# PSUM bank layout of the attention layer: output-accumulator bank, score-ring banks and the accumulator's zeroing

A Trainium2 kernel in raw Bass, reviewed for correctness before it was run.

## The reference

~~~python
import numpy as np
import jax
import jax.numpy as jnp
def _softmax(x, axis=-1):
    return jax.nn.softmax(x, axis=axis)
def _gelu(x):
    return jax.nn.gelu(x, approximate=True)
def _silu(x):
    return jax.nn.silu(x)
def _sigmoid(x):
    return jax.nn.sigmoid(x)
def _layernorm(x, axis=-1, eps=1e-05):
    m = jnp.mean(x, axis=axis, keepdims=True)
    v = jnp.var(x, axis=axis, keepdims=True)
    return (x - m) / jnp.sqrt(v + eps)
def _scatter_add(tgt, idx, src, axis=0):
    return tgt.at[idx].add(src)
def _segment_sum(src, seg, n):
    return jax.ops.segment_sum(src, seg, n)
kernel_name = 'mk_macaron_d2_jaxref_r8_792da3'
def setup_inputs(seed: int=0):
    np.random.seed(seed)
    _w = jnp.asarray
    def _L0_attn_setup():
        import jax, jax.numpy as jnp
        import numpy as np
        B, T, D = (2, 256, 128)
        N_HEADS = 16
        HEAD_DIM = D // N_HEADS
        key = jax.random.key(seed)
        ks = jax.random.split(key, 5)
        s = 0.02
        return {'x': jax.random.normal(ks[0], (B, T, D), jnp.float32), 'wq': jax.random.normal(ks[1], (D, D), jnp.float32) * s, 'wk': jax.random.normal(ks[2], (D, D), jnp.float32) * s, 'wv': jax.random.normal(ks[3], (D, D), jnp.float32) * s, 'wo': jax.random.normal(ks[4], (D, D), jnp.float32) * s, 'bo': jnp.zeros((D,), jnp.float32)}
    _L0_attn_in = _L0_attn_setup()
    def _L0_ffn_setup():
        import jax, jax.numpy as jnp
        import numpy as np
        LN_EPS = 1e-12
        key = jax.random.key(seed)
        ks = jax.random.split(key, 8)
        B, S, H, I, E = (4, 256, 128, 512, 8)
        sH = 1.0 / np.sqrt(H)
        sI = 1.0 / np.sqrt(I)
        return {'hidden_states': jax.random.normal(ks[0], (B, S, H), dtype=jnp.float32), 'Wr': jax.random.uniform(ks[1], (E, H), jnp.float32, -sH, sH), 'W1': jax.random.uniform(ks[2], (E, H, I), jnp.float32, -sH, sH), 'b1': jax.random.uniform(ks[3], (E, I), jnp.float32, -sH, sH), 'Wo': jax.random.uniform(ks[4], (I, H), jnp.float32, -sI, sI), 'bo': jax.random.uniform(ks[5], (H,), jnp.float32, -sI, sI), 'gamma': jnp.ones((H,), jnp.float32), 'beta': jnp.zeros((H,), jnp.float32)}
    _L0_ffn_in = _L0_ffn_setup()
    def _L1_attn_setup():
        import jax, jax.numpy as jnp
        import numpy as np
        import math
        N_EMBD = 128
        N_HEAD = 16
        N_LAYER = 12
        key = jax.random.key(seed)
        kx, kw, kb = jax.random.split(key, 3)
        B, T, C = (4, 256, N_EMBD)
        x = jax.random.normal(kx, (B, T, C), dtype=jnp.float32)
        bound = 1.0 / math.sqrt(C)
        W = jax.random.uniform(kw, (3 * C, C), minval=-bound, maxval=bound, dtype=jnp.float32)
        W = W * (1.0 / math.sqrt(N_LAYER * 2))
        b = jax.random.uniform(kb, (3 * C,), minval=-bound, maxval=bound, dtype=jnp.float32)
        return {'x': x, 'W': W, 'b': b}
    _L1_attn_in = _L1_attn_setup()
    def _L1_ffn_setup():
        import jax, jax.numpy as jnp
        import numpy as np
        EPS = 1e-05
        def _quantize(W):
            gamma = jnp.mean(jnp.abs(W))
            return jnp.clip(jnp.round(W / (gamma + EPS)), -1.0, 1.0)
        key = jax.random.key(seed)
        k_x, k_w1, k_b1, k_w2, k_b2 = jax.random.split(key, 5)
        n_embd = 128
        d_ff = 4 * n_embd
        B, S = (4, 512)
        bound1 = 1.0 / np.sqrt(n_embd)
        bound2 = 1.0 / np.sqrt(d_ff)
        x = jax.random.normal(k_x, (B, S, n_embd), dtype=jnp.float32)
        W1 = jax.random.uniform(k_w1, (d_ff, n_embd), jnp.float32, -bound1, bound1)
        b1 = jax.random.uniform(k_b1, (d_ff,), jnp.float32, -bound1, bound1)
        W2 = jax.random.uniform(k_w2, (n_embd, d_ff), jnp.float32, -bound2, bound2)
        b2 = jax.random.uniform(k_b2, (n_embd,), jnp.float32, -bound2, bound2)
        return {'x': x, 'W1': W1, 'b1': b1, 'W2': W2, 'b2': b2}
    _L1_ffn_in = _L1_ffn_setup()
    _d = {'L0_attn_x': _L0_attn_in['x'], 'L0_attn_wq': _L0_attn_in['wq'], 'L0_attn_wk': _L0_attn_in['wk'], 'L0_attn_wv': _L0_attn_in['wv'], 'L0_attn_wo': _L0_attn_in['wo'], 'L0_attn_bo': _L0_attn_in['bo'], 'L0_ffn_Wr': _L0_ffn_in['Wr'], 'L0_ffn_W1': _L0_ffn_in['W1'], 'L0_ffn_b1': _L0_ffn_in['b1'], 'L0_ffn_Wo': _L0_ffn_in['Wo'], 'L0_ffn_bo': _L0_ffn_in['bo'], 'L0_ffn_gamma': _L0_ffn_in['gamma'], 'L0_ffn_beta': _L0_ffn_in['beta'], 'L1_attn_W': _L1_attn_in['W'], 'L1_attn_b': _L1_attn_in['b'], 'L1_ffn_W1': _L1_ffn_in['W1'], 'L1_ffn_b1': _L1_ffn_in['b1'], 'L1_ffn_W2': _L1_ffn_in['W2'], 'L1_ffn_b2': _L1_ffn_in['b2']}
    _x0 = _d['L0_attn_x']
    _d['L0_attn_x'] = jax.random.normal(jax.random.fold_in(jax.random.key(seed), 1), (1, 2048, 128), dtype=_x0.dtype)
    del _x0
    return _d
def reference(L0_attn_x, L0_attn_wq, L0_attn_wk, L0_attn_wv, L0_attn_wo, L0_attn_bo, L0_ffn_Wr, L0_ffn_W1, L0_ffn_b1, L0_ffn_Wo, L0_ffn_bo, L0_ffn_gamma, L0_ffn_beta, L1_attn_W, L1_attn_b, L1_ffn_W1, L1_ffn_b1, L1_ffn_W2, L1_ffn_b2):
    def _L0_attn_ref(x, wq, wk, wv, wo, bo):
        import jax, jax.numpy as jnp
        import numpy as np
        B, T, D = (2, 256, 128)
        N_HEADS = 16
        HEAD_DIM = D // N_HEADS
        b, t, _ = x.shape
        def split_heads(y):
            return y.reshape(b, t, N_HEADS, HEAD_DIM).transpose(0, 2, 1, 3)
        q = split_heads(x @ wq)
        k = split_heads(x @ wk)
        v = split_heads(x @ wv)
        scores = jnp.einsum('bhqd,bhkd->bhqk', q, k)
        causal = jnp.tril(jnp.ones((t, t), bool))
        scores = jnp.where(causal, scores, -jnp.inf)
        attn = jax.nn.softmax(scores / np.sqrt(HEAD_DIM).astype(np.float32), axis=-1)
        ctx = jnp.einsum('bhqk,bhkd->bhqd', attn, v)
        ctx = ctx.transpose(0, 2, 1, 3).reshape(b, t, D)
        return ctx @ wo + bo
    def _L0_ffn_ref(hidden_states, Wr, W1, b1, Wo, bo, gamma, beta):
        import jax, jax.numpy as jnp
        import numpy as np
        LN_EPS = 1e-12
        B, S, H = hidden_states.shape
        E = Wr.shape[0]
        x = hidden_states.reshape(-1, H)
        router_logits = x @ Wr.T
        expert_idx = jnp.argmax(jax.nn.softmax(router_logits, axis=-1), axis=-1)
        inter = jnp.zeros((x.shape[0], W1.shape[2]), dtype=x.dtype)
        for e in range(E):
            mask = (expert_idx == e)[:, None].astype(x.dtype)
            inter = inter + mask * jax.nn.gelu(x @ W1[e] + b1[e], approximate=False)
        y = inter @ Wo + bo + x
        mu = jnp.mean(y, axis=-1, keepdims=True)
        var = jnp.mean(jnp.square(y - mu), axis=-1, keepdims=True)
        out = (y - mu) * jax.lax.rsqrt(var + LN_EPS) * gamma + beta
        return out.reshape(B, S, H)
    def _L1_attn_ref(x, W, b):
        import jax, jax.numpy as jnp
        import numpy as np
        import math
        N_EMBD = 128
        N_HEAD = 16
        N_LAYER = 12
        B, T, C = x.shape
        H = N_HEAD
        D = C // H
        qkv = jnp.einsum('btc,oc->bto', x, W) + b
        q, k, v = jnp.split(qkv, 3, axis=-1)
        q = q.reshape(B, T, H, D).transpose(0, 2, 1, 3)
        k = k.reshape(B, T, H, D).transpose(0, 2, 1, 3)
        v = v.reshape(B, T, H, D).transpose(0, 2, 1, 3)
        att = jnp.einsum('bhtd,bhsd->bhts', q, k) / math.sqrt(D)
        causal = jnp.tril(jnp.ones((T, T), dtype=bool))
        att = jnp.where(causal, att, -jnp.inf)
        att = jax.nn.softmax(att, axis=-1)
        y = jnp.einsum('bhts,bhsd->bhtd', att, v)
        return y.transpose(0, 2, 1, 3).reshape(B, T, C)
    def _L1_ffn_ref(x, W1, b1, W2, b2):
        import jax, jax.numpy as jnp
        import numpy as np
        EPS = 1e-05
        def _quantize(W):
            gamma = jnp.mean(jnp.abs(W))
            return jnp.clip(jnp.round(W / (gamma + EPS)), -1.0, 1.0)
        Wq1 = _quantize(W1)
        Wq2 = _quantize(W2)
        h = jax.nn.relu(jnp.einsum('bsd,fd->bsf', x, Wq1) + b1)
        out = jnp.einsum('bsf,df->bsd', h, Wq2) + b2
        return out
    x = L0_attn_x
    x = x + 0.5 * _L0_ffn_ref(_layernorm(x, axis=-1), L0_ffn_Wr, L0_ffn_W1, L0_ffn_b1, L0_ffn_Wo, L0_ffn_bo, L0_ffn_gamma, L0_ffn_beta)
    x = x + _L0_attn_ref(_layernorm(x, axis=-1), L0_attn_wq, L0_attn_wk, L0_attn_wv, L0_attn_wo, L0_attn_bo)
    x = x + 0.5 * _L0_ffn_ref(_layernorm(x, axis=-1), L0_ffn_Wr, L0_ffn_W1, L0_ffn_b1, L0_ffn_Wo, L0_ffn_bo, L0_ffn_gamma, L0_ffn_beta)
    x = x + 0.5 * _L1_ffn_ref(_layernorm(x, axis=-1), L1_ffn_W1, L1_ffn_b1, L1_ffn_W2, L1_ffn_b2)
    x = x + _L1_attn_ref(_layernorm(x, axis=-1), L1_attn_W, L1_attn_b)
    x = x + 0.5 * _L1_ffn_ref(_layernorm(x, axis=-1), L1_ffn_W1, L1_ffn_b1, L1_ffn_W2, L1_ffn_b2)
    return x
_drawn_inputs = setup_inputs
def setup_inputs(seed=0):
    import zlib
    import numpy as np
    out = dict(_drawn_inputs(seed))
    spreads = {'L0_attn_bo': (0.0, 0.1), 'L0_ffn_gamma': (1.0, 0.2), 'L0_ffn_beta': (0.0, 0.1)}
    factors = {'L0_attn_wq': 8.0,
     'L0_attn_wk': 8.0,
     'L0_attn_wv': 8.0,
     'L0_attn_wo': 8.0,
     'L0_ffn_b1': 5.837,
     'L0_ffn_bo': 3.652,
     'L1_attn_W': 64.0,
     'L1_attn_b': 64.0,
     'L1_ffn_b1': 8.0,
     'L1_ffn_b2': 192.801}
    for name, (base, spread) in spreads.items():
        noise = np.random.default_rng([zlib.crc32(name.encode()), seed]).standard_normal(out[name].shape)
        drawn = base * np.exp(spread * noise) if base else spread * noise
        out[name] = jnp.asarray(drawn.astype(out[name].dtype))
    for name, factor in factors.items():
        out[name] = (out[name] * factor).astype(out[name].dtype)
    return out
~~~

## The kernel before

This version passed the check below.

Parts that the change does not touch are left out, as marked.

~~~python
import itertools
from contextlib import ExitStack
import concourse.bass as bass
from concourse import mybir
F32 = mybir.dt.float32
BF16 = mybir.dt.bfloat16
F16 = mybir.dt.float16
I32 = mybir.dt.int32
ALU = mybir.AluOpType
ACT = mybir.ActivationFunctionType
AX = mybir.AxisListType
P = 128
T = 2048
D = 128
NB = T // P
CH = 512
NCH = T // CH
BPC = CH // P
H = 16
DH = D // H
G = 4
NG = H // G
SCALE = float(DH) ** -0.5
E = 8
HID = 512
HT = HID // P
X_SCALE = 4096.0
NEG = -1.0e30
NPART = 3
DENSE = 1
TILES = 20
TGROUPS = TILES // BPC
assert TILES >= (NCH - DENSE) * BPC + E - 1
TERMS = 3
HIGH_ROWS, LOW_ROW = (slice(0, 3, 2), slice(0, 2)), (1, 2)
STORES = 4
SLOT = 32
COLS = P // SLOT
MAX_ROW = TERMS
MAX_PARTS = 2
MAX_UNIT = 16384.0
VW = 32
# ... lines 43 to 55 left out
def macaron_layers(nc, x_in, wq, wk, wv, wo, bo, wr, w1, b1, wo2, bo2, gamma, beta,
# ... lines 57 to 60 left out
    def sb(name, shape, dt=F32):
        if name not in buffers:
            buffers[name] = stack.enter_context(nc.sbuf_tensor(name, shape, dt))
        return buffers[name]
    def sem(name):
        names[0] += 1
        return stack.enter_context(nc.semaphore(f"{name}_{names[0]}"))
    with stack:
        blk = stack.enter_context(nc.Block())
        psum = stack.enter_context(nc.psum_tensor("psum", [P, 8, CH], F32))
# ... lines 71 to 114 left out
        slot_dram = [nc.dram_tensor(f"{n}_rows", [H, DH, TERMS + 1, T], F16, kind="Internal").ap() for n in ("q", "k")]
        region_dram = nc.dram_tensor("expert_regions", [E * T, D], F32, kind="Internal").ap()
        sorted_dram = nc.dram_tensor("sorted_rows", [TILES * P, D], F32, kind="Internal").ap()
# ... lines 118 to 169 left out
        class Norms:
# ... lines 171 to 175 left out
            def begin(self, dve, own, scratch, chunk):
                if self.arrived and chunk in self.arrived:
                    rows = slice(chunk * BPC, (chunk + 1) * BPC)
                    dve.wait_ge(self.arrived[chunk], 16 * BPC)
                    own.wait()
# ... lines 181 to 189 left out
            PIECES = 6
# ... lines 191 to 281 left out
        def expert_layer(first, order, given, norms, next_norms, released=None, following=None):
# ... lines 283 to 289 left out
            AHEAD_E, NX = 3, 4
# ... lines 291 to 293 left out
            MASK_BANKS, DOWN_BANK, PREP_BANK = 4, 6, 7
# ... lines 295 to 302 left out
            if first:
# ... lines 304 to 306 left out
                N_LATER = 16
# ... lines 308 to 339 left out
                rest_rows_stored = sem("rest_rows_stored")
            if first:
                def row(ap):
                    return bass.AP(tensor=ap.tensor, offset=ap.offset, ap=[[0, P], [1, ap.shape[0]]])
                @blk.sync
                def _(sp):
# ... lines 346 to 374 left out
                    for half in range(2):
                        rows = slice(half * E * T // 2, (half + 1) * E * T // 2)
                        sp.dma_start(region_dram[rows, :].rearrange("(p r) d -> p (r d)", p=P),
                                     zeros).then_inc(rest_rows_stored, 16)
# ... lines 379 to 382 left out
            def _(pe):
# ... lines 384 to 390 left out
                def logits(n):
                    pe.wait_ge(xnt_ready, n + 1)
                    if first and n == 0:
                        pe.wait_ge(weights_on_dve, 2)
                    for i in range(BPC):
# ... lines 396 to 415 left out
                def expert(k):
                    n, e = divmod(k, E)
                    pe.wait_ge(xmask_ready, k + 1)
                    if first and n == 0:
                        pe.wait_ge(w1_split, e + 1)
                    for t in range(HT):
# ... lines 422 to 428 left out
                def biases(n):
                    pe.wait_ge(oht_ready, n + 1)
                    if first and n == 0:
                        pe.wait_ge(b1_moved, 16 * NPART)
                    for t in range(HT):
                        pe.matmul(psum[:, t, :], b1_parts[0:NPART * E, t * P:(t + 1) * P], onehot_t[:, n % 2, :],
                                  start=False, stop=True).then_inc(experts_done, 1)
                def down(n):
                    pe.wait_ge(gelu_done, HT * (n + 1))
                    if n >= 1:
                        pe.wait_ge(y_ready, n)
                    if first and n == 0:
                        pe.wait_ge(later_loaded, 16 * N_LATER)
                    if first and n == 2:
                        pe.wait_ge(tern_copied, 1)
                    for i in range(BPC):
# ... lines 445 to 486 left out
                if released:
                    pe.wait_ge(*released)
                if first:
                    weights_max()
                else:
# ... lines 492 to 496 left out
                for n in range(NCH):
                    for e in range(E):
# ... lines 499 to 508 left out
                        if e == 3 and n + 1 < NCH:
                            choices(n + 1)
                        if first and (n, e) == (1, 5):
                            other_weights_a()
                        if first and (n, e) == (2, 6):
                            other_weights_b()
                        if first and (n, e) in ((3, 0), (3, 2)):
                            qk_scales(e // 2)
                        if following and (n, e) == (3, 5):
                            pe.wait_ge(mask_ready, NCH * E)
                            following.transposes(pe, 0)
                        if following and (n, e) == (3, 6):
                            if first:
                                pe.wait_ge(qk_scaled, 1)
                            following.queries_keys(pe, 0)
# ... lines 524 to 566 left out
            def _(pool):
                if first:
                    pool.memset(ident[:, :], 0.0).then_inc(masks_zeroed, 1)
                    pool.memset(ident_bf[:, :], 0.0).then_inc(masks_zeroed, 1)
# ... lines 571 to 611 left out
            def _(dve):
# ... lines 613 to 621 left out
                def choose(n):
# ... lines 623 to 630 left out
                    own.wait()
                    if first and n == 0:
                        dve.wait_ge(masks_done, 5)
                    rank_b = rank[:, :].rearrange("p (a e) -> p a e", a=1).broadcast_to([P, BPC, E])
# ... lines 635 to 737 left out
                def qk_scales(part):
# ... lines 739 to 753 left out
                    else:
# ... lines 755 to 774 left out
                        dve.tensor_scalar(bias_cols[:, 0:2], bias_cols[:, 0:2], qk_scale[:, 1:2], None,
                                          ALU.mult).then_inc(qk_scaled, 1)
                if first:
                    dve.wait_ge(x_loaded[0], 16)
                if given < 1:
                    normalise(0)
                if first:
                    scale_of_w1()
                else:
                    rest_of_x(0)
                    choose(0)
                for k in range(NCH * E):
                    n, e = divmod(k, E)
                    if first and n == 0:
                        split_w1(e)
                    dve.wait_ge(mask_ready, k + 1)
# ... lines 791 to 796 left out
                    if e == 1 and given <= n + 1 < NCH:
                        if first and n == 0:
                            dve.wait_ge(x_loaded[1], 16)
                        normalise(n + 1)
# ... lines 801 to 808 left out
                    if e == 7 and n >= 1:
                        next_norm(n - 1)
                    if first and (n, e) == (0, 3):
                        split_b1()
                    if first and (n, e) == (0, 7):
                        other_weights_a()
                    if first and (n, e) == (1, 7):
                        other_weights_b()
                    if first and (n, e) == (2, 7):
                        other_weights_c()
                        qk_scales(0)
                    if first and n == 3 and e in (2, 4):
                        qk_scales(e // 2)
                finish(NCH - 1)
            return y_ready, NCH
        def sorting_expert_layer(dense, batches, norms, next_norms, features, released):
            s1, s2 = NormScratch("norm"), NormScratch("norm_out")
            XBUFS, AHEAD_E, NX = 3, 3, 4
            sorted_chunks = [c for batch in batches for c in batch]
            late = sorted_chunks[-1]
            SORTED = len(sorted_chunks) * BPC
            place_in = {c: n * BPC for n, c in enumerate(sorted_chunks + [dense])}
            turned_cols = {c: slice(n * CH, (n + 1) * CH) for n, c in enumerate([dense] + sorted_chunks)}
            dense_rows = slice(dense * BPC, (dense + 1) * BPC)
            dense_at = place_in[dense]
            x_parts = parts[:, 0:2 * XBUFS * CH].rearrange("p (n r t) -> p n r t", n=XBUFS, r=2)
# ... lines 835 to 860 left out
            MASK_BANKS, T_BANKS, SPARE_BANK, DOWN_BANK, PREP_BANK = 4, 4, 5, 6, 7
            BATCH_BANK = DOWN_BANK
# ... lines 863 to 873 left out
            LANDED, STORED = 16 * BPC, 16 * BPC + 16
# ... lines 875 to 880 left out
            TURN_ORDER = [dense] + sorted_chunks
            DENSE_LOGITS, FIRST_LOGITS, LATE_LOGITS = 1, 2, 3
            def slots_of_group(n):
                c = dense if n == 0 else sorted_chunks[(n - 1) % len(sorted_chunks)]
                return c * BPC, (c + 1) * BPC
            count_psum, first_psum, back_psum = (psum[0:E, DOWN_BANK, 0:1], psum[0:E, DOWN_BANK, 1:2],
# ... lines 887 to 892 left out
            def _(pe):
# ... lines 894 to 907 left out
                def ranks(n, bank):
                    pe.wait_ge(chosen, n + 2)
                    lo, count = place_in[batches[n][0]], len(batches[n]) * BPC
                    out = psum[:, bank, 0:count * E].rearrange("p (b e) -> p b e", e=E)
                    pe.matmul(out, ones_bf[:, :], blocks_of(region_rows[:, :], count), start=True, stop=False)
# ... lines 913 to 926 left out
                def mask_of(e):
                    if e >= 2:
                        pe.wait_ge(mask_ready, e - 1)
                    elif e == 1:
                        pe.wait_ge(turned_out, len(TURN_ORDER) - 1)
                    for i in range(BPC):
                        last = pe.matmul(psum[:, MASK_BANKS + e % 2, i * P:(i + 1) * P],
# ... lines 934 to 1087 left out
            def _(pool):
                def join(n):
                    lo, hi = slots_of_group(n + 1)
                    pool.wait_ge(group_moved[n], LANDED)
                    if n >= len(sorted_chunks):
                        pool.wait_ge(y_normed, n - len(sorted_chunks) + 1)
                    pool.tensor_tensor(x_plus[:, lo:hi, :], x_sorted[:, n * BPC:(n + 1) * BPC, :], bcast_blocks(bo2_bc, BPC),
                                       ALU.add).then_inc(joined, 1)
# ... lines 1096 to 1100 left out
                def add_beta(c):
                    rows = slice(c * BPC, (c + 1) * BPC)
                    norms.wait(pool, c)
                    pool.tensor_tensor(x_res[:, rows, :], x_res[:, rows, :], bcast_blocks(beta_half, BPC),
# ... lines 1105 to 1120 left out
                for n in range(TGROUPS):
                    scale(n)
                    if n + len(sorted_chunks) < TGROUPS:
                        join(n + len(sorted_chunks))
                next_norms.wait(pool, dense)
                pool.tensor_tensor(x_plus[:, dense_rows, :], x_res[:, dense_rows, :], bcast_blocks(fb2_half, BPC),
# ... lines 1127 to 1138 left out
            def _(dve):
# ... lines 1140 to 1163 left out
                def places(n, bank):
                    lo, count = place_in[batches[n][0]], len(batches[n]) * BPC
                    blocks = slice(lo, lo + count)
                    dve.wait_ge(ranks_done, n + 1)
                    own(dve.tensor_tensor(tied[:, 0:count, :], psum[:, bank, 0:count * E].rearrange("p (b e) -> p b e", e=E),
# ... lines 1169 to 1179 left out
                def table(step):
                    if step == 0:
                        dve.wait_ge(placed, len(batches))
                        dve.sem_inc(table_step, 1)
                        return
# ... lines 1185 to 1230 left out
                def finish(n):
# ... lines 1232 to 1239 left out
                    if n == 1:
                        dve.wait_ge(scattered, 16 * SORTED)
                    if n > len(sorted_chunks):
                        dve.wait_ge(group_moved[n - 1 - len(sorted_chunks)], STORED)
                    for b in range(lo, hi):
                        apply = norm_apply(dve, s2, xn, x_plus, b)
# ... lines 1246 to 1476 left out
        HALF = NG // 2
        STEPS = [(g, c) for c in range(NCH) for g in range(HALF)] + \
                [(g, c) for c in reversed(range(NCH)) for g in range(HALF, NG)]
        AHEAD = 2
        SLACK = 3
        UNIT_FIXED, QUAD_FIXED = 100, 500
# ... lines 1483 to 1501 left out
        def units_beside_quads():
            deadlines, quad_cost, unit_cost = [], [0], [0]
            for n, s in enumerate(STEPS):
                if n >= AHEAD:
                    for u in max_units_of(s):
                        unit_cost.append(unit_cost[-1] + banks_of_unit(u) * UNIT_FIXED + columns_of_unit(u))
                    deadlines.append((len(quad_cost) - 1 - SLACK, len(unit_cost) - 1))
                for q in quads_of(s):
                    quad_cost.append(quad_cost[-1] + QUAD_FIXED + columns_of_quad(q))
            counts, done = [], 0
            for t in range(len(quad_cost) - 1):
                pace = max([(unit_cost[u] - unit_cost[done]) / (quad_cost[q] - quad_cost[t]) for q, u in deadlines
                            if q > t], default=0)
                target = unit_cost[done] + pace * (quad_cost[t + 1] - quad_cost[t])
                count = 0
                while done + count + 1 < len(unit_cost) and unit_cost[done + count] < target - 1e-6:
                    count += 1
                counts.append(count)
                done += count
            return counts
        TURNS = [t for s in STEPS[:AHEAD] for t in ((None, max_units_of(s)), (None, []))]
        units_left = [u for s in STEPS[AHEAD:] for u in max_units_of(s)]
        for q, count in zip([q for s in STEPS for q in quads_of(s)], units_beside_quads()):
            TURNS.append((q, units_left[:count]))
            units_left = units_left[count:]
        assert not units_left
        TURNS += [(None, [])] * 5
        parts_stored = [sem(f"parts_stored{i}") for i in range(2)]
        q_landed = [sem(f"q_landed{n}") for n in range(NCH)]
        k_landed = [sem(f"k_landed{n}") for n in range(NCH)]
        negmax_landed = [sem(f"negmax_landed{i}") for i in range(4)]
        def attention_layer(proj, layer, projected, given, next_norms, next_given, released):
            s1 = NormScratch("norm")
            ctx = xn
            NP = 4
            probs = hidden[:, :, :, :].rearrange("p a (b c) q -> p (a b) c q", c=2)
            out_t = xn_t[:, 0:2 * CH].rearrange("p (a q) -> p a q", a=2)
            ctx_t = parts[:, :].bitcast(F32)
            recip = sb("recip", [P, 2, BPC, G])
            part_max = sb("part_max", [P, 2, G, BPC, NCH])
            neg_max = sb("neg_max", [P, 2, G * BPC])
            nm_parts = sb("nm_parts", [G * BPC, 2, MAX_PARTS, P], F16)
            q_loads = [1 + G // 2] + [1] * (NCH - 1)
            k_loads = [G // 2] + [G] * (NCH - 1)
            stored_before = 16 * STORES * (NCH // 2) * layer
            negmax_before = 16 * MAX_PARTS * (len(STEPS) // 4) * layer
            def rows_of(h):
                return slice(SLOT * h, SLOT * (h + 1))
            def load_k_rows(engine, n, h):
                cols = slice(n * CH, (n + 1) * CH)
                return engine.dma_start(k_slots[rows_of(h), h::G, cols],
                                        slot_dram[1].rearrange("(g h) d i t -> h (d i) g t", h=G)[h, :, :, cols])
            ring_read, ring_full, o_bank_set = sem("ring_read"), sem("ring_full"), sem("o_bank_set")
            negmax_ready = sem("negmax_ready")
            scores_done, exp_done, pv_done = sem("scores_done"), sem("exp_done"), sem("pv_done")
            out_copied = sem("out_copied")
            S_TILES, O_BANK, RING_BANKS = 3, 4, (5, 6, 3, 7)
            RING = len(RING_BANKS)
            LATE_NORM, LAST_PROJECTION = 1, 3
            step_no = {s: i for i, s in enumerate(STEPS)}
            quad_no = {q: i for i, q in enumerate(q for q, _ in TURNS if q)}
            diagonal = {q for q in quad_no if q[1] >= BPC * q[0][1]}
            def first_query(q):
                (_, c), j = q
                return max(0, j - BPC * c) * P
            def late_work():
                plan, ended_m, ended_q = [], [], []
                for q, units in TURNS:
                    m_now = [u[0] for u in units if u == max_units_of(u[0])[-1]]
                    q_now = [q[0]] if q and q[1] == BPC * (q[0][1] + 1) - 1 else []
                    plan.append((m_now, ended_m[-1] if ended_m else [], ended_q[-1] if ended_q else [],
                                 ended_q[-2] if len(ended_q) > 1 else []))
                    ended_m.append(m_now)
                    ended_q.append(q_now)
                return plan
            PLAN = late_work()
            tail, norm_turn = {}, {}
            for turn, (_, _, _, turn_out) in enumerate(PLAN):
                for g, c in turn_out:
                    if g == NG - 1:
                        if projected:
                            tail.setdefault(turn + 1, []).append(("turned", c))
                            tail.setdefault(turn + 2, []).append(("project", c))
                        if c in next_norms.order[:next_given]:
                            summed = turn + 2 if projected else turn
                            for piece in range(Norms.PIECES):
                                norm_turn.setdefault(summed + 1 + piece, []).append((c, piece))
            RING_ITEMS, ring_no, ring_end, ring_slots = [], {}, {}, [0]
            def banks_of_item(item):
                return banks_of_unit(item[1]) if item[0] == "scores" else 1
            def slots_of_item(item):
                return ring_end[item] - ring_no[item]
            def bank_of(item):
                return RING_BANKS[(ring_end[item] - 1) % RING]
            def pair_banks(item):
                first = RING_BANKS[(ring_end[item] - 2) % RING]
                return slice(5, 7) if first == 5 else slice(3, 8, 4)
            for (_, units), (_, turn_max, _, turn_out) in zip(TURNS, PLAN):
                RING_ITEMS.append([("scores", u) for u in sorted(units, key=banks_of_unit, reverse=True)] +
                                  [("max", s) for s in turn_max] + [("out", s) for s in turn_out])
                RING_ITEMS[-1] += tail.get(len(RING_ITEMS) - 1, [])
                for item in RING_ITEMS[-1]:
                    ring_no[item] = ring_slots[0]
                    ring_slots[0] += banks_of_item(item) + (ring_slots[0] % 2 if banks_of_item(item) == 2 else 0)
                    ring_end[item] = ring_slots[0]
            last_unit = {s: max(end - 1 for item, end in ring_end.items()
                                if item[0] == "scores" and item[1][0] == s) for s in STEPS}
            def rows32(m):
                return slice(SLOT * m, SLOT * (m + 1))
            def diagonal_part(rows, heads):
                return rows.rearrange("p (a k) -> p a k", a=heads)[:, :, -P:]
            def repeated(mask, heads):
                return mask[:, :].rearrange("p (a k) -> p a k", a=1).broadcast_to([P, heads, P])
            @blk.tensor
            def _(pe):
                def score_tile(q, pr):
                    (g, c), j = q
                    off = first_query(q)
                    if j == 0 and pr == 0:
                        pe.wait_ge(negmax_landed[step_no[q[0]] % 4],
                                   negmax_before + 16 * MAX_PARTS * (step_no[q[0]] // 4 + 1))
                    masked = q in diagonal and pr == 0
                    columns = [slice(off, off + P), slice(off + P, CH)] if masked and off + P < CH else [slice(off, CH)]
                    for cols in columns:
                        for par in range(2):
                            tile = G * quad_no[q] + 2 * pr + par
                            if cols.start == off and not masked and tile >= S_TILES:
                                pe.wait_ge(exp_done, tile - S_TILES + 1)
                            rows = rows_of(2 * pr + par)
                            last = pe.matmul(psum[:, tile % S_TILES, cols],
                                             k_slots[rows, G * g + 2 * pr + par, j * P:(j + 1) * P],
                                             q_slots[rows, g, c * CH + cols.start:c * CH + cols.stop],
                                             start=not masked, stop=(q not in diagonal or masked) and cols.stop == CH)
                            if cols.stop == CH and (q not in diagonal or masked):
                                last.then_inc(scores_done, 1)
                def mask_tile(q, pr):
                    off = first_query(q)
                    for par in range(2):
                        tile = G * quad_no[q] + 2 * pr + par
                        if pr == 0 and tile >= S_TILES:
                            pe.wait_ge(exp_done, tile - S_TILES + 1)
                        for m in range(COLS):
                            last = pe.matmul(psum[rows32(m), tile % S_TILES, off:off + P],
                                             ident_bf[:, rows32(m)], later_keys[:, :], start=(pr == 0), stop=(pr == 1))
                        if pr == 1:
                            last.then_inc(scores_done, 1)
                def values(q):
                    (g, c), j = q
                    n = quad_no[q]
                    off = first_query(q)
                    pe.wait_ge(exp_done, G * (n + 1))
                    if j == 0:
                        pe.wait_ge(*((out_copied, step_no[q[0]]) if step_no[q[0]] else (o_bank_set, 1)))
                    for h in range(G):
                        last = pe.matmul(psum[VW * h:VW * h + DH + 1, O_BANK, off:CH],
                                         v_aug[:, j, G * g + h, :],
                                         probs[:, (2 * n + h // 2) % NP, h % 2, off:CH],
                                         start=(j == 0), stop=(j == BPC * (c + 1) - 1))
                    last.then_inc(pv_done, 1)
                def ring_item(item):
                    kind, what = item
                    bank, slots = bank_of(item), slots_of_item(item)
                    if ring_end[item] > RING:
                        pe.wait_ge(ring_read, ring_end[item] - RING)
                    if kind == "scores":
                        (g, c), i, kc, h0, heads = what
# ... lines 1668 to 1693 left out
                    elif kind == "turned":
                        pe.wait_ge(ring_read, ring_end["out", (NG - 1, what)])
                        for i in range(BPC):
                            last = pe.transpose(psum[:, bank, i * P:(i + 1) * P], ctx[:, what * BPC + i, :], ident[:, :])
                    elif kind == "project":
                        pe.wait_ge(ring_read, ring_end["turned", what])
                        for i in range(BPC):
                            b = what * BPC + i
# ... lines 1702 to 1717 left out
                pe.wait_ge(proj.v_ready, NCH - 1)
                previous = None
                for turn, ((q, _), items) in enumerate(zip(TURNS, RING_ITEMS)):
                    if turn == LAST_PROJECTION:
                        proj.transposes(pe, NCH - 1)
                        proj.queries_keys(pe, NCH - 1)
                        proj.values(pe, NCH - 1)
                    if turn == LAST_PROJECTION + 1:
                        pe.wait_ge(proj.lo_ready, 2 * NCH)
                        pe.wait_ge(proj.v_ready, NCH)
                    half = (len(items) + 1) // 2
                    if q in diagonal:
                        mask_tile(q, 0)
                    if q:
                        score_tile(q, 0)
                    for item in items[:half]:
                        ring_item(item)
                    if q:
                        score_tile(q, 1)
                    if q in diagonal:
                        mask_tile(q, 1)
                    if previous:
                        values(previous)
                    for item in items[half:]:
                        ring_item(item)
                    previous = q
            @blk.scalar
            def _(act):
                scale = act.alloc_register(f"exp_scale{layer}")
                act.wait_ge(qk_scaled, 1)
                act.reg_load(scale, exp_scale[0:1, layer:layer + 1].bitcast(I32))
                for n in range(proj.ahead, NCH):
                    proj.high_parts(act, n)
                for (q, _), (_, _, copy_out, _) in zip(TURNS, PLAN):
                    if q:
                        n = quad_no[q]
                        off = first_query(q)
                        for h in range(G):
                            tile = G * n + h
                            act.wait_ge(scores_done, tile + 1)
                            if n >= NP // 2 and h == 0:
                                act.wait_ge(pv_done, n - NP // 2 + 1)
                            act.activation(probs[:, (2 * n + h // 2) % NP, h % 2, off:CH], psum[:, tile % S_TILES, off:CH],
                                           ACT.Exp, scale=scale).then_inc(exp_done, 1)
                    for s in copy_out:
                        k = step_no[s]
                        last_quad = quad_no[(s, BPC * (s[1] + 1) - 1)]
                        act.wait_ge(pv_done, last_quad + 1)
                        if k >= 2:
                            act.wait_ge(ring_full, ring_end["out", STEPS[k - 2]])
                        act.copy(out_t[:, k % 2, :], psum[:, O_BANK, :]).then_inc(out_copied, 1)
            @blk.vector
            def _(dve):
                own = dve_chain.on(dve)
                dve.wait_ge(proj.lo_ready, 2)
                dve.memset(psum[:, O_BANK, :], 0.0).then_inc(o_bank_set, 1)
                for n in range(NCH - 1):
                    if n >= proj.ahead:
                        proj.low_parts(dve, n)
                    proj.values_out(dve, n)
                for turn, (items, (m_now, _, _, _)) in enumerate(zip(RING_ITEMS, PLAN)):
                    if turn == LATE_NORM:
                        for chunk in proj.norms.order[given:]:
                            proj.norms.make(dve, own, s1, chunk)
                    if turn == LAST_PROJECTION:
                        proj.low_parts(dve, NCH - 1)
                        proj.values_out(dve, NCH - 1)
                        dve.wait_ge(proj.xnt_psum, NCH)
                    for item in items:
                        kind, what = item
                        bank = bank_of(item)
                        dve.wait_ge(ring_full, ring_end[item])
                        if kind == "scores" and banks_of_item(item) == 2:
                            s, i, kc, h0, heads = what
                            dve.tensor_reduce(part_max[:, step_no[s] % 2, h0:h0 + heads, i, kc], psum[:, pair_banks(item), :],
                                              axis=AX.X, op=ALU.max).then_inc(ring_read, slots_of_item(item))
                        elif kind == "scores":
                            s, i, kc, h0, heads = what
                            w = unit_width(s, i, kc)
                            dve.tensor_reduce(part_max[:, step_no[s] % 2, h0:h0 + heads, i, kc],
                                              psum[:, bank, 0:heads * w].rearrange("p (a k) -> p a k", a=heads),
                                              axis=AX.X, op=ALU.max).then_inc(ring_read, 1)
                        elif kind == "turned":
                            dve.tensor_copy(ctx_t[:, what * CH:(what + 1) * CH], psum[:, bank, :]).then_inc(ring_read, 1)
                        elif kind == "project":
                            rows = x_res[:, what * BPC:(what + 1) * BPC, :]
                            own(dve.tensor_tensor(rows, rows, bcast_blocks(bo_bc, BPC), ALU.add))
                            own.wait()
                            dve.tensor_tensor(rows, psum[:, bank, :].rearrange("p (b d) -> p b d", d=D), rows,
                                              ALU.add).then_inc(ring_read, 1)
                            dve.wait_ge(ring_read, ring_end[item])
                        elif kind == "max":
                            k = step_no[what]
                            if k >= 2:
                                dve.wait_ge(negmax_landed[(k - 2) % 4], negmax_before + 16 * MAX_PARTS * ((k - 2) // 4 + 1))
                            src = psum[0:G * BPC, bank, 0:P]
                            own(dve.tensor_scalar(nm_parts[:, k % 2, 0, :], src, 1.0 / MAX_UNIT, None, ALU.mult))
                            own.wait()
                            dve.scalar_tensor_tensor(out=nm_parts[:, k % 2, 1, :], in0=src, scalar=1.0 / MAX_UNIT,
                                                     in1=nm_parts[:, k % 2, 0, :], op0=ALU.mult,
                                                     op1=ALU.subtract).then_inc(ring_read, 1)
                            dve.wait_ge(ring_read, ring_end[item])
                        else:
                            (g, c), k = what, step_no[what]
                            rows = psum[:, bank, :].rearrange("p (b h w) -> p b h w", h=G, w=VW)
                            own(dve.reciprocal(recip[:, k % 2, :, :], rows[:, :, :, DH]))
                            own.wait()
                            r = recip[:, k % 2, :, :].rearrange("p b (h a) -> p b h a", a=1)
                            dst = ctx[:, c * BPC:(c + 1) * BPC, g * G * DH:(g + 1) * G * DH]
                            dve.tensor_tensor(dst.rearrange("p b (h d) -> p b h d", d=DH), rows[:, :, :, 0:DH],
                                              r.broadcast_to([P, BPC, G, DH]), ALU.mult).then_inc(ring_read, 1)
                            dve.wait_ge(ring_read, ring_end[item])
                            if g == NG - 1 and not projected:
                                rows = slice(c * BPC, (c + 1) * BPC)
                                own(dve.tensor_tensor(x_res[:, rows, :], ctx[:, rows, :], x_res[:, rows, :], ALU.add))
                    for s in m_now:
                        k = step_no[s]
                        dve.wait_ge(ring_read, last_unit[s] + 1)
                        if k >= 2:
                            dve.wait_ge(ring_full, ring_end["max", STEPS[k - 2]])
                        dve.tensor_reduce(neg_max[:, k % 2, :],
                                          part_max[:, k % 2, :, :, 0:s[1] + 1].rearrange("p h i c -> p (h i) c"),
# ... lines 1840 to 1849 left out
            def _(sp):
                def slots_of(n):
                    c = proj.order[n]
                    cols = slice(c * CH, (c + 1) * CH)
                    if n >= 2:
                        sp.wait_ge(parts_stored[n % 2], stored_before + 16 * STORES * (n // 2))
# ... lines 1856 to 1873 left out
                for k, (g, c) in enumerate(STEPS):
                    if k == AHEAD:
                        slots_of(NCH - 1)
                    sp.wait_ge(ring_read, ring_end["max", STEPS[k]])
                    for r in range(MAX_PARTS):
                        sp.dma_start(q_slots[MAX_ROW + r * (TERMS + 1)::SLOT, g, c * CH:(c + 1) * CH],
                                     nm_parts[:, k % 2, r, :]).then_inc(negmax_landed[k % 4], 16)
                for i in range(4):
                    sp.wait_ge(negmax_landed[i], negmax_before + 16 * MAX_PARTS * len(STEPS[i::4]))
            return ring_read, ring_slots[0]
        UP, DOWN = (0, 1, 2, 3), (3, 2, 1, 0)
        LATER = (3, 0, 1, 2)
# ... lines 1886 to 1894 left out
_INS = ['L0_attn_x', 'L0_attn_wq', 'L0_attn_wk', 'L0_attn_wv', 'L0_attn_wo', 'L0_attn_bo', 'L0_ffn_Wr', 'L0_ffn_W1',
        'L0_ffn_b1', 'L0_ffn_Wo', 'L0_ffn_bo', 'L0_ffn_gamma', 'L0_ffn_beta', 'L1_attn_W', 'L1_attn_b', 'L1_ffn_W1',
        'L1_ffn_b1', 'L1_ffn_W2', 'L1_ffn_b2']
_OUT_SHAPE = (1, T, D)
def kernel(**inputs):
# ... lines 1900 to 1905 left out
    for name in _INS:
        a = _np.ascontiguousarray(inputs[name])
        arrays[f"in_{name}_dram"] = a
        args.append(nc.dram_tensor(f"in_{name}_dram", a.shape, _mybir.dt.from_np(a.dtype), kind="ExternalInput").ap())
    out = nc.dram_tensor("out_0_dram", _OUT_SHAPE, _mybir.dt.float32, kind="ExternalOutput").ap()
# ... lines 1911 to 1914 left out
~~~

## The change

The attention layer's eight PSUM banks are laid out in a straight line: score tiles in banks 0 to 2, the output accumulator in bank 3 and the four-slot ring in banks 4 to 7. A two-bank ring item then always covers two adjacent banks, so `bank_of` and `pair_banks` become plain arithmetic. The accumulator's zero fill moves behind the loop that evacuates the first three projected chunks, so it runs once the projections have left bank 3.

~~~diff
--- before.py
+++ after.py
@@ -1554,10 +1554,9 @@
             ring_read, ring_full, o_bank_set = sem("ring_read"), sem("ring_full"), sem("o_bank_set")
             negmax_ready = sem("negmax_ready")
             scores_done, exp_done, pv_done = sem("scores_done"), sem("exp_done"), sem("pv_done")
             out_copied = sem("out_copied")
-            S_TILES, O_BANK, RING_BANKS = 3, 4, (5, 6, 3, 7)
-            RING = len(RING_BANKS)
+            S_TILES, O_BANK, RING_BANKS, RING = 3, 3, 4, 4
             LATE_NORM, LAST_PROJECTION = 1, 3
             step_no = {s: i for i, s in enumerate(STEPS)}
             quad_no = {q: i for i, q in enumerate(q for q, _ in TURNS if q)}
             diagonal = {q for q in quad_no if q[1] >= BPC * q[0][1]}
@@ -1591,12 +1590,11 @@
                 return banks_of_unit(item[1]) if item[0] == "scores" else 1
             def slots_of_item(item):
                 return ring_end[item] - ring_no[item]
             def bank_of(item):
-                return RING_BANKS[(ring_end[item] - 1) % RING]
+                return RING_BANKS + (ring_end[item] - 1) % RING
             def pair_banks(item):
-                first = RING_BANKS[(ring_end[item] - 2) % RING]
-                return slice(5, 7) if first == 5 else slice(3, 8, 4)
+                return slice(bank_of(item) - 1, bank_of(item) + 1)
             for (_, units), (_, turn_max, _, turn_out) in zip(TURNS, PLAN):
                 RING_ITEMS.append([("scores", u) for u in sorted(units, key=banks_of_unit, reverse=True)] +
                                   [("max", s) for s in turn_max] + [("out", s) for s in turn_out])
                 RING_ITEMS[-1] += tail.get(len(RING_ITEMS) - 1, [])
@@ -1769,13 +1767,13 @@
             @blk.vector
             def _(dve):
                 own = dve_chain.on(dve)
                 dve.wait_ge(proj.lo_ready, 2)
-                dve.memset(psum[:, O_BANK, :], 0.0).then_inc(o_bank_set, 1)
                 for n in range(NCH - 1):
                     if n >= proj.ahead:
                         proj.low_parts(dve, n)
                     proj.values_out(dve, n)
+                dve.memset(psum[:, O_BANK, :], 0.0).then_inc(o_bank_set, 1)
                 for turn, (items, (m_now, _, _, _)) in enumerate(zip(RING_ITEMS, PLAN)):
                     if turn == LATE_NORM:
                         for chunk in proj.norms.order[given:]:
                             proj.norms.make(dve, own, s1, chunk)
~~~

## The check

The check is the build for the chip, then a run in the instruction-level simulator with its race detector on. The run must end, and the outputs must be finite and agree with the reference within bounds. The ways it can end:

A. it passes
B. a data race: two accesses to the same memory (SBUF, PSUM or DRAM) that nothing orders, a PSUM bank conflict among them
C. a semaphore race: a wait that different increments can meet, or an increment or clear that is not ordered with a wait and can change what the wait sees
D. deadlock or hang: instructions wait on each other for ever, whether the build finds the cycle, the simulator stops, or the run times out
E. NaN or inf turns up in an output or on the way
F. wrong values: finite, but they differ from the reference by more than the check allows
G. a read of memory that was never written or still holds another tile's data, or an access out of bounds
H. the build refuses the kernel: no space, an operand or instruction that the hardware rules do not allow, or a check of the builder such as low-precision accumulation
I. the chip stops the program with an error

## The review, before the run

**Bank arithmetic.** `bank_of` gives 4 + (ring_end - 1) % 4, which covers banks 4 to 7. The padding `ring_slots[0] % 2` starts every pair on an even slot. A pair's `ring_end` is therefore even, `bank_of` is 5 or 7, and `pair_banks` is slice(4,6) or slice(6,8). No pair wraps. Score tiles use `tile % S_TILES`, banks 0 to 2, and O is bank 3, so the three sets are disjoint. PE's pair write is in an omitted part. It had to serve the old (3,7) pair, so it presumably goes through `pair_banks`. A direct subscript of `RING_BANKS` there would now fail at build.

**Ring counts.** Slot numbering, `ring_full`, `ring_read` and the reuse wait `ring_end[item] - RING` are unchanged, with RING still 4. Each bank is reused every fourth slot, as before.

**Accumulator.** `o_bank_set` still gets one increment and is still awaited by the first `values` call (`j == 0`, step 0). That call comes after turn 4. The DVE loop now ahead of the memset needs only chunks 0 to 2, and PE itself waits for those with `pe.wait_ge(proj.v_ready, NCH - 1)`. No cycle forms. Later steps wait on `out_copied`. Only 9 rows of each 32 are written by `values`, while ACT copies the whole bank.

**Memset against earlier users of bank 3.** Preceding layers' accesses are ordered through the earlier DVE finish. If chunk 1 or 2 projects into bank 3, `low_parts` and `values_out` precede the memset on the same engine. No completion wait separates the last `values_out` from the memset. If that instruction reads bank 3, this is a write behind a read on one in-order engine. The old code placed `wait_ge(proj.lo_ready, 2)` just before its memset, so this is a modest suspicion.

**Ring start.** PE's first ring write, now in bank 4, comes after `v_ready >= 3`. By then chunk 2's high and low parts and values have been taken out. The old ring already relied on this.

**Least trusted place: the last projection at turn 3.** PE issues `proj.transposes`, `queries_keys` and `values` for chunk 3 with up to four ring slots unread.
- Assuming full-bank heads, step (0,0) takes about 11 slots and its max one, and step (1,0) about 11 more. PE then knows only `ring_read >= 19` of 23.
- `LATE_NORM` is DVE turn 1 and so does not cover the turn 2 reads. The `negmax_ready` wait for step 1 comes later.
- Without an extra wait inside `proj`, chunk 3 must avoid every ring bank. The old layout allowed {0,1,2,4}; the new one allows {0,1,2,3}. Bank 4 is the danger: PE would overwrite scores that DVE has not reduced.

The projection's bank table is not visible, but the old version limits it. The old bank 4 memset waited only for chunk 0's low parts, so in the first attention layer it was unordered with chunk 1's transposes and its query and key writes, and those could not use bank 4. If banks alternate by parity, chunk 3 shares chunk 1's banks and likely stays within {0,1,2}, which is safe now. A special bank choice for the last chunk would break this.

If chunk 3 writes bank 3, that is harmless. PE's ring waits put the write behind the memset, finite residue in unused rows is enough, and PE waits `lo_ready >= 2 * NCH` and `v_ready >= NCH` before quads.

**Hand-over.** `released` is the full `ring_read` total. The last "out" read follows `out_copied`, so bank 3 is drained before the next layer's PE writes. The PSUM page of the Trainium skill requires ordering per bank and quadrant, and the existing waits are by bank.

**Numerics, shapes.** Values, dtypes and operand sizes are unchanged. `psum[:, 6:8, :]` is a contiguous form of the earlier strided view.

Chances: A 0.59, B 0.27, C 0.02, D 0.03, E 0.02, F 0.03, G 0.01, H 0.02, I 0.01.

Forecast: A

## The result

The version failed with a data race.

~~~text
RaceCondition: Single-core race (core 0)
WRITE(psum) without proper synchronization with prior op READ(psum) which is DVE instruction #396, but this WRITE is only synchronized with DVE instructions through #393.
Prior Instruction I-10473 : DVE TensorCopy wait:S[v_psum_29]>=3 out=[dt.float32@v_aug_set+1152:[[2304, 128], [9, 64], [1, 8]]] in=[dt.float32@psum_set+1536:[[4096, 128], [1, 512]]]  update:S[v_ready_30]++1
Current Instruction I-10474 : DVE Memset out=[dt.float32@psum_set+1536:[[4096, 128], [1, 512]]] mode=Const constant=0  update:S[o_bank_set_87]++1
~~~

## The repair

A later version passed the same check. Against the failing version:

~~~diff
--- before.py
+++ after.py
@@ -1766,21 +1766,22 @@
                         act.copy(out_t[:, k % 2, :], psum[:, O_BANK, :]).then_inc(out_copied, 1)
             @blk.vector
             def _(dve):
                 own = dve_chain.on(dve)
                 dve.wait_ge(proj.lo_ready, 2)
                 for n in range(NCH - 1):
                     if n >= proj.ahead:
                         proj.low_parts(dve, n)
                     proj.values_out(dve, n)
-                dve.memset(psum[:, O_BANK, :], 0.0).then_inc(o_bank_set, 1)
                 for turn, (items, (m_now, _, _, _)) in enumerate(zip(RING_ITEMS, PLAN)):
                     if turn == LATE_NORM:
+                        dve.wait_ge(proj.v_ready, NCH - 1)
+                        dve.memset(psum[:, O_BANK, :], 0.0).then_inc(o_bank_set, 1)
                         for chunk in proj.norms.order[given:]:
                             proj.norms.make(dve, own, s1, chunk)
                     if turn == LAST_PROJECTION:
                         proj.low_parts(dve, NCH - 1)
                         proj.values_out(dve, NCH - 1)
                         dve.wait_ge(proj.xnt_psum, NCH)
                     for item in items:
                         kind, what = item
                         bank = bank_of(item)
~~~

## Why

**The fault.** The tool names two neighbouring DVE instructions, I-10473 and I-10474, that share one PSUM bank.

The prior one is a TensorCopy that reads `psum_set+1536`. A PSUM row holds 8 × 512 = 4096 fp32 elements, so 1536 is the start of bank 3, and `[1, 512]` is the whole bank. It writes `v_aug_set+1152`. A `v_aug` row is 16 blocks × 16 heads × 9 = 2304 elements, so 1152 is block 8, the start of chunk 2. It waits for `v_psum_29` to reach 3 and increments `v_ready_30`.

This is the end of `proj.values_out(dve, n)` in the last trip of `for n in range(NCH - 1)`, which is n = 2. The memset follows that loop directly, and the instruction numbers agree.

The current instruction is `dve.memset(psum[:, O_BANK, :], 0.0).then_inc(o_bank_set, 1)`. The change set `O_BANK` to 3 and put the memset right behind the loop. It carries no wait, and no wait stands between it and the copy.

When the memset is reached, the detector counts DVE instructions as known complete only through #393, while the copy is #396. Program order between these two DVE instructions does not count as completion for it. The overwrite of bank 3 is therefore unordered with the read, a write after read.

In the version before, the memset hit bank 4 ahead of the loop, and that version passed.

**The repair.** It takes the memset out of its place behind the loop and re-inserts it at turn `LATE_NORM` (1), behind `dve.wait_ge(proj.v_ready, NCH - 1)`.

- The tool shows the copy adding 1 to `v_ready`, and the loop makes three trips. With one increment a trip, as PE's waits for `NCH - 1` and later `NCH` also suggest, the count reaches 3 only when the n = 2 copy is complete. The wait is a real completion edge onto the instruction the tool names, so it cures the fault and does not merely silence the check.
- The move may order the pair by itself. Turn 0 has ring items, and DVE waits on `ring_full` for them. PE issues them only after its own `pe.wait_ge(proj.v_ready, NCH - 1)`. Wait and move were not run apart. The smallest repair would be the wait alone in front of the memset where it stood (not run).
- The later place is in time. Turns 0 to 3 carry no quad, the first quad is in turn 4, and `values(previous)` first waits on `o_bank_set` in turn 5.

The bank arithmetic is not part of the fault. `RING_BANKS`, `bank_of` and `pair_banks` are the same in the failing version and in the repaired version that passed.

**Not settled.** The evidence does not say what DVE instructions #394 and #395 are.

## On a chip

Nothing shown settles it. The Trainium skill's page "VectorE: DVE Perf Modes" measures stale data for a same-engine read after a write with no semaphore, and says a next instruction that is not held starts before the pipe drains, but it measures no write after a read. If the memset did overtake the copy, zeros would enter `v_aug` for chunk 2 and the attention output would be wrong; if the engine takes in all of the copy's input first, only the checker objects.

## The review in hindsight

The review described the exact pair and then forecast A. It wrote: "No completion wait separates the last `values_out` from the memset. If that instruction reads bank 3, this is a write behind a read on one in-order engine." It then called this "a modest suspicion" and gave B 0.27.

Two things were left unchecked. The first was the bank. The body of `values_out` is left out, but moving the memset behind the loop matters for bank 3 only if the loop still uses that bank. The paragraph under The change points to that: "so it runs once the projections have left bank 3".

The second was whether one engine's order is enough for the detector. The kernel puts `own.wait()` or `dve.wait_ge(ring_read, ring_end[item])` between dependent DVE instructions again and again, which shows that completion is tracked by semaphore even within DVE. The visible cases are mostly reads after writes, so this was a strong hint and not proof.

Its least trusted place, chunk 3 against ring bank 4, was not the fault. The repaired version keeps that layout and passed.

## What to carry to other kernels

When a buffer or PSUM bank is given a new role and its initialising write is moved behind the last old reader, look for a completion wait between the two, even when both run on the same engine. The race detector here did not accept program order on DVE for a write after a read. A semaphore the reader already increments, such as `v_ready` here, may serve for the wait without a new one; check that the awaited count includes that reader's own increment.
